# A change to a kernel

A Trainium2 kernel in Tile for eight cores. Each change is traced through the code before it is run; then its result is given, and at the end why.

## The inputs

From the reference program:

~~~python
kernel_name = 'mk_seq_preln_d1_jaxref_r2_0fa339'
~~~

The reference program's inputs, by name, type and shape, before any split over the cores:

~~~text
L0_attn_x: bfloat16 [2, 4096, 512]
L0_attn_ln_gamma: bfloat16 [512]
L0_attn_ln_beta: bfloat16 [512]
L0_attn_W_in: bfloat16 [2048, 512]
L0_attn_conv_w: bfloat16 [1024, 1, 4]
L0_attn_conv_b: bfloat16 [1024]
L0_attn_A_log: bfloat16 [1024, 16]
L0_attn_D_param: bfloat16 [1024]
L0_attn_W_xproj: bfloat16 [33, 1024]
L0_attn_W_dt: bfloat16 [1024, 33]
L0_attn_b_dt: bfloat16 [1024]
L0_attn_W_out: bfloat16 [512, 1024]
L0_ffn_cond: bfloat16 [4, 2048, 256]
L0_ffn_mask: bfloat16 [4, 2048]
L0_ffn_W_shared: bfloat16 [512, 512]
L0_ffn_W_expert: bfloat16 [512, 512]
L0_ffn_W_gate: bfloat16 [512, 7]
L0_ffn_bias: bfloat16 [512]
~~~

## The kernel

This version passes the check below.

~~~python
from concourse import mybir
import concourse.bass as bass
DT = mybir.dt
ALU = mybir.AluOpType
ACTF = mybir.ActivationFunctionType
AX = mybir.AxisListType
BF = DT.bfloat16
FP = DT.float32
T = 512
NCH = 8
NS = 16
EPS = 1e-5
CH4 = ("core_b", "hbm")
def input_shard_spec():
    return {
        "L0_attn_conv_w": (CH4, None, None),
        "L0_attn_conv_b": (CH4,),
        "L0_attn_A_log": (CH4, None),
        "L0_attn_D_param": (CH4,),
        "L0_attn_W_dt": (CH4, None),
        "L0_attn_b_dt": (CH4,),
        "L0_attn_W_xproj": (None, CH4),
        "L0_attn_W_out": (None, CH4),
    }
def kernel(tc, ins, outs):
    nc = tc.nc
    V, S, G, PE = nc.vector, nc.scalar, nc.gpsimd, nc.tensor
    x_in = ins["L0_attn_x"]
    out = outs[0]
    pid = nc.partition_id()
    b = pid // 4
    q = pid % 4
    xgd = [nc.dram_tensor(f"xgd{c}", [8, 128, 512], BF) for c in range(NCH)]
    cd = [nc.dram_tensor(f"cd{c}", [NS, T], BF) for c in range(NCH)]
    og = [nc.dram_tensor(f"og{c}", [8, 128, 512], BF) for c in range(NCH)]
    import contextlib
    with contextlib.ExitStack() as es:
        cp = es.enter_context(tc.tile_pool(name="const", bufs=1))
        pers = es.enter_context(tc.tile_pool(name="pers", bufs=1))
        wk = es.enter_context(tc.tile_pool(name="wk", bufs=2))
        sm = es.enter_context(tc.tile_pool(name="sm", bufs=4))
        ap_ = es.enter_context(tc.tile_pool(name="ap", bufs=4))
        gp = es.enter_context(tc.tile_pool(name="gp", bufs=3))
        psw = es.enter_context(tc.psum_pool(name="psw", bufs=3))
        psy = es.enter_context(tc.psum_pool(name="psy", bufs=2))
        psm = es.enter_context(tc.psum_pool(name="psm", bufs=3))
        rvd = [nc.dram_tensor(f"rvd{c}", [128, 8, 256], BF) for c in range(NCH - 1)]
        rlast = pers.tile([128, 8, 256], BF, name="rlast")
        recv = rvd + [rlast]
        g0 = [pers.tile([128, T], BF, name="g0B"), pers.tile([128, T], BF, name="g0C"), pers.tile([8, T], BF, name="g0D")]
        xpd = [nc.dram_tensor(f"xpd{c}", [8, 33, T], BF) for c in range(NCH)]
        idf = cp.tile([128, 128], FP, name="idf")
        ident = cp.tile([128, 128], BF, name="ident")
        G.memset(idf[:], 1.0)
        G.affine_select(out=idf[:], in_=idf[:], pattern=[[-1, 128]], compare_op=ALU.is_equal,
                        fill=0.0, base=0, channel_multiplier=1)
        V.tensor_copy(out=ident[:], in_=idf[:])
        dmat = cp.tile([128, 129], BF, name="dmat")
        V.memset(dmat[:], 0.0)
        V.tensor_copy(out=dmat[:, 1:129], in_=idf[:])
        V.tensor_sub(out=dmat[:, 0:128], in0=dmat[:, 0:128], in1=ident[:])
        drep = cp.tile([128, 129, NS], BF, name="drep")
        V.tensor_copy(out=drep[:], in_=dmat[:].unsqueeze(2).to_broadcast([128, 129, NS]))
        mhalf = cp.tile([128, 4], FP, name="mhalf")
        V.memset(mhalf[:], -0.5)
        ones1 = cp.tile([1, 128], BF, name="ones1")
        V.memset(ones1[:], 1.0)
        def load(shape, src, name, eng=None, dt=BF):
            t = cp.tile(shape, dt, name=name)
            (eng or nc.sync).dma_start(out=t[:], in_=src)
            return t
        def x_own_tile(t, tok):
            nc.sync.dma_start(out=t, in_=x_in[bass.ds(b, 1), tok, :].rearrange("o p f -> (o p) f"))
        def ln_tiles(xts):
            n = len(xts)
            mv = sm.tile([128, 4, 2], FP, name="mv")
            for i, xt in enumerate(xts):
                st = sm.tile([128, 6], FP, name="bst")
                V.bn_stats(out=st[:], in_=xt[:])
                V.bn_aggr(out=mv[:, i, :], in_=st[:])
            vv = sm.tile([128, 4], FP, name="vv")
            V.tensor_scalar(out=vv[:, 0:n], in0=mv[:, 0:n, 1], scalar1=1.0 + EPS, scalar2=EPS * EPS,
                            op0=ALU.mult, op1=ALU.add)
            rs = sm.tile([128, 4], FP, name="rs")
            G.tensor_tensor(out=rs[:, 0:n], in0=vv[:, 0:n], in1=mhalf[:, 0:n], op=ALU.pow)
            res = []
            for i, xt in enumerate(xts):
                xn = wk.tile([128, 512], BF, name="xn")
                V.tensor_scalar(out=xn[:], in0=xt[:], scalar1=mv[:, i, 0:1], scalar2=rs[:, i:i + 1],
                                op0=ALU.subtract, op1=ALU.mult)
                tp = psm.tile([128, 4, 128], BF, name="tp", tag="mm")
                for k in range(4):
                    PE.transpose(out=tp[:, k, :], in_=xn[:, k * 128:(k + 1) * 128], identity=ident[:])
                res.append(tp)
            return res
        x0 = [wk.tile([128, 512], BF, name="x0", tag="xt", bufs=4) for j in range(4)]
        for j in range(4):
            x_own_tile(x0[j][:], slice(j * 128, (j + 1) * 128))
        win = wk.tile([128, 4, 512], BF, name="win", tag="wnat", bufs=1)
        W_in = ins["L0_attn_W_in"]
        nc.scalar.dma_start(out=win[:, 0:2, :], in_=W_in[bass.ds(q * 256, 256), :].rearrange("(m p) k -> p m k", p=128))
        nc.scalar.dma_start(out=win[:, 2:4, :], in_=W_in[bass.ds(q * 256 + 1024, 256), :].rearrange("(m p) k -> p m k", p=128))
        gam = load([128, 4], ins["L0_attn_ln_gamma"][:].rearrange("(k p) -> p k", p=128), "gam")
        bet = load([128, 4], ins["L0_attn_ln_beta"][:].rearrange("(k p) -> p k", p=128), "bet")
        cw = load([128, 2, 4], ins["L0_attn_conv_w"][:].rearrange("(m p) o k -> p m (o k)", p=128), "cw")
        cb = load([128, 2], ins["L0_attn_conv_b"][:].rearrange("(m p) -> p m", p=128), "cb")
        al = load([128, 2, NS], ins["L0_attn_A_log"][:].rearrange("(m p) n -> p m n", p=128), "al")
        dp = load([128, 2], ins["L0_attn_D_param"][:].rearrange("(m p) -> p m", p=128), "dp")
        wdt = load([128, 2, 33], ins["L0_attn_W_dt"][:].rearrange("(m p) k -> p m k", p=128), "wdt")
        bdt = load([128, 2], ins["L0_attn_b_dt"][:].rearrange("(m p) -> p m", p=128), "bdt")
        wxp = load([33, 256], ins["L0_attn_W_xproj"][:], "wxp")
        wout = load([128, 4, 256], ins["L0_attn_W_out"][:].rearrange("(j p) d -> p j d", p=128), "wout")
        wg = load([128, 4, 7], ins["L0_ffn_W_gate"][:].rearrange("(k p) e -> p k e", p=128), "wg")
        fb = load([1, 512], ins["L0_ffn_bias"][:].rearrange("(o f) -> o f", o=1), "fb")
        def f32(src, shape, name):
            t = cp.tile(shape, FP, name=name)
            V.tensor_copy(out=t[:], in_=src)
            return t
        gamf = f32(gam[:], [128, 4], "gamf")
        cbf = f32(cb[:], [128, 2], "cbf")
        cwf = f32(cw[:], [128, 2, 4], "cwf")
        dpf = f32(dp[:], [128, 2], "dpf")
        bdtf = f32(bdt[:], [128, 2], "bdtf")
        A = cp.tile([128, 2, NS], FP, name="A")
        S.activation(A[:], al[:], ACTF.Exp)
        V.tensor_scalar(out=A[:], in0=A[:], scalar1=-1.0, scalar2=None, op0=ALU.mult)
        Ab = cp.tile([128, 2, NS], FP, name="Ab")
        V.tensor_scalar(out=Ab[:], in0=A[:], scalar1=0.001, scalar2=None, op0=ALU.mult)
        iA = cp.tile([128, 2, NS], FP, name="iA")
        V.tensor_scalar(out=iA[:], in0=A[:], scalar1=1e-8, scalar2=None, op0=ALU.add)
        V.reciprocal(out=iA[:], in_=iA[:])
        iAb = cp.tile([128, 2, NS], BF, name="iAb")
        V.tensor_copy(out=iAb[:], in_=iA[:])
        iAr = cp.tile([128, 2, NS], FP, name="iAr")
        V.tensor_copy(out=iAr[:], in_=iAb[:])
        wt = cp.tile([128, 4, 4, 128], BF, name="wt")
        biasx = cp.tile([128, 4], FP, name="biasx")
        bps = psm.tile([128, 4], FP, name="bps", tag="mm")
        for k in range(4):
            tp = psm.tile([128, 4, 128], BF, name="tp", tag="mm")
            for m in range(4):
                PE.transpose(out=tp[:, m, :], in_=win[:, m, k * 128:(k + 1) * 128], identity=ident[:])
            wraw = wk.tile([128, 4, 128], BF, name="wraw", bufs=1)
            S.copy(wraw[:], tp[:])
            V.tensor_scalar(out=wt[:, k, :, :], in0=wraw[:], scalar1=gamf[:, k:k + 1], scalar2=None, op0=ALU.mult)
            for m in range(4):
                PE.matmul(bps[:, m:m + 1], lhsT=wraw[:, m, :], rhs=bet[:, k:k + 1], start=(k == 0 and m == 0),
                          stop=(k == 3 and m == 3), skip_group_check=True)
        V.tensor_copy(out=biasx[:], in_=bps[:])
        cdg = cp.tile([128, 2, 4, 128], BF, name="cdg")
        idg = cp.tile([128, 2, NS, 128], BF, name="idg")
        for m in range(2):
            for k in range(4):
                V.tensor_scalar(out=cdg[:, m, k, :], in0=ident[:], scalar1=cwf[:, m, k:k + 1], scalar2=None, op0=ALU.mult)
        wxT = cp.tile([128, 2, 33], BF, name="wxT")
        tp = psm.tile([128, 2, 34], BF, name="tpx", tag="mm")
        for m in range(2):
            PE.transpose(out=tp[:, m, 0:33], in_=wxp[:, m * 128:(m + 1) * 128], identity=ident[0:33, 0:33])
        V.tensor_copy(out=wxT[:], in_=tp[:, :, 0:33])
        selF = cp.tile([128, NS], FP, name="selF")
        V.tensor_reduce(out=selF[:], in_=idf[:].rearrange("p (r n) -> p n r", n=NS), axis=AX.X, op=ALU.add)
        bp2 = cp.tile([128, 2], FP, name="bp2")
        V.tensor_reduce(out=bp2[:], in_=idf[:].rearrange("p (h r) -> p h r", h=2), axis=AX.X, op=ALU.add)
        b82 = cp.tile([8, 2], FP, name="b82")
        V.tensor_reduce(out=b82[:], in_=idf[0:8, 0:8].rearrange("p (h r) -> p h r", h=2), axis=AX.X, op=ALU.add)
        pm = cp.tile([128, 1], FP, name="pm")
        V.tensor_copy(out=pm[:], in_=bp2[:, bass.ds(b, 1)])
        pm8 = cp.tile([8, 1], FP, name="pm8")
        V.tensor_copy(out=pm8[:], in_=b82[:, bass.ds(b, 1)])
        sel = cp.tile([128, NS], BF, name="sel")
        V.tensor_scalar(out=sel[:], in0=selF[:], scalar1=pm[:, 0:1], scalar2=None, op0=ALU.mult)
        wdB = cp.tile([128, 2, 128], BF, name="wdB")
        wdC = cp.tile([128, 2, 128], BF, name="wdC")
        wd0 = cp.tile([8, 2, 128], BF, name="wd0")
        for m in range(2):
            for o, dst in ((1, wdB), (17, wdC)):
                rep = wk.tile([128, 8, NS], BF, name="rep", bufs=1)
                V.tensor_copy(out=rep[:], in_=wdt[:, m, o:o + NS].unsqueeze(1).to_broadcast([128, 8, NS]))
                tp = psm.tile([128, 128], BF, name="tpw", tag="mm")
                PE.transpose(out=tp[:], in_=rep[:].rearrange("p r n -> p (r n)"), identity=ident[:])
                V.tensor_scalar(out=dst[:, m, :], in0=tp[:], scalar1=pm[:, 0:1], scalar2=None, op0=ALU.mult)
            rep0 = wk.tile([128, 8], BF, name="rep0")
            V.tensor_copy(out=rep0[:], in_=wdt[:, m, 0:1].to_broadcast([128, 8]))
            tp = psm.tile([8, 128], BF, name="tpw0", tag="mm")
            PE.transpose(out=tp[:], in_=rep0[:], identity=ident[:])
            V.tensor_scalar(out=wd0[:, m, :], in0=tp[:], scalar1=pm8[:, 0:1], scalar2=None, op0=ALU.mult)
        iAT = cp.tile([NS, 2, 128], BF, name="iAT")
        for m in range(2):
            tp = psm.tile([NS, 128], BF, name="tpi", tag="mm")
            PE.transpose(out=tp[:], in_=iAb[:, m, :], identity=ident[:])
            V.tensor_copy(out=iAT[:, m, :], in_=tp[:])
        woT = cp.tile([128, 2, 512], BF, name="woT")
        wsT = cp.tile([128, 4, 512], BF, name="wsT")
        weT = cp.tile([128, 4, 512], BF, name="weT")
        carry = [cp.tile([128, NS], BF, name=f"carry{m}") for m in range(2)]
        def late_weights():
            for m in range(2):
                for n in range(NS):
                    G.tensor_scalar(out=idg[:, m, n, :], in0=ident[:], scalar1=iAr[:, m, n:n + 1], scalar2=0.0,
                                    op0=ALU.mult, op1=ALU.add)
        def ffn_weights():
            for m in range(2):
                tp = psm.tile([128, 4, 128], BF, name="tp", tag="mm")
                for j in range(4):
                    PE.transpose(out=tp[:, j, :], in_=wout[:, j, m * 128:(m + 1) * 128], identity=ident[:])
                S.copy(woT[:, m, :], tp[:].rearrange("p a b -> p (a b)"))
                yield
            for nm, dst in (("L0_ffn_W_shared", wsT), ("L0_ffn_W_expert", weT)):
                src = wk.tile([128, 4, 512], BF, name="wffn", tag="wnat", bufs=1)
                nc.sync.dma_start(out=src[:], in_=ins[nm][:].rearrange("(j p) k -> p j k", p=128))
                for k in range(4):
                    tp = psm.tile([128, 4, 128], BF, name="tp", tag="mm")
                    for j in range(4):
                        PE.transpose(out=tp[:, j, :], in_=src[:, j, k * 128:(k + 1) * 128], identity=ident[:])
                    S.copy(dst[:, k, :], tp[:].rearrange("p a b -> p (a b)"))
                    yield
        cc = es.enter_context(tc.collective(
            replica_groups=[list(range(8))],
            shared_outs=[t[:] for t in recv + g0 + xgd[1:] + xpd[1:] + og], sems=4 * NCH))
        sems = cc.sems
        st = [dict() for _ in range(NCH)]
        def fe0(c):
            d = st[c]
            xt = wk.tile([128, 512], BF, name="xt", tag="xt", bufs=4)
            nc.sync.dma_start(out=xt[:], in_=x_in[bass.ds(b, 1), bass.ds(q * 128 + c * T, 128), :].rearrange("o p f -> (o p) f"))
            yield
            (tp,) = ln_tiles([xt])
            snd = wk.tile([128, 512], BF, name="xsnd", bufs=1)
            S.copy(snd[:], tp[:].rearrange("p a b -> p (a b)"))
            yield
            n = cc.remote_dma_broadcast_einops(xgd[c][:], snd[:], remote_sem=sems[4 * c], repeat="R p f -> S R p f")
            cc.wait_inc(sems[4 * c], n, acquire=[xgd[c][:]])
            xnT = wk.tile([128, 4, 4, 128], BF, name="xnT", bufs=2)
            nc.sync.dma_start(out=xnT[:].rearrange("p j k t -> p j (k t)"),
                              in_=xgd[c][bass.ds(b * 4, 4)].rearrange("j p f -> p j f"))
            d["xnT"] = xnT
            yield
        def fe1(c):
            d = st[c]
            xnT = d["xnT"]
            xpre = wk.tile([128, 2, T + 3], BF, name="xpre", bufs=2)
            d["xpre"] = xpre
            if c == 0:
                V.memset(xpre[:, :, 0:3], 0.0)
            else:
                G.tensor_copy(out=xpre[:, :, 0:3], in_=st[c - 1]["xpre"][:, :, T:T + 3])
            for m in range(2):
                ps = psm.tile([128, T], FP, name="ps_in", tag="mm")
                for k in range(4):
                    PE.matmul(ps[:], lhsT=wt[:, k, m, :], rhs=xnT[:, :, k, :], start=(k == 0), stop=(k == 3))
                S.activation(xpre[:, m, 3:T + 3], ps[:], ACTF.Identity, bias=biasx[:, m:m + 1])
                yield
            xs = wk.tile([128, 2, T], BF, name="xs", bufs=3)
            zs = wk.tile([128, 2, T], BF, name="zs", bufs=3)
            d["xs"], d["zs"] = xs, zs
            for m in range(2):
                ps = psm.tile([128, T], FP, name="ps_cv", tag="mm")
                for k in range(4):
                    PE.matmul(ps[:], lhsT=cdg[:, m, k, :], rhs=xpre[:, m, k:k + T], start=(k == 0), stop=(k == 3))
                S.activation(xs[:, m, :], ps[:], ACTF.Silu, bias=cbf[:, m:m + 1])
            for m in range(2):
                ps = psm.tile([128, T], FP, name="ps_z", tag="mm")
                for k in range(4):
                    PE.matmul(ps[:], lhsT=wt[:, k, 2 + m, :], rhs=xnT[:, :, k, :], start=(k == 0), stop=(k == 3))
                S.activation(zs[:, m, :], ps[:], ACTF.Silu, bias=biasx[:, 2 + m:3 + m])
            yield
            ps = psm.tile([33, T], FP, name="ps_xp", tag="mm")
            for m in range(2):
                PE.matmul(ps[:], lhsT=wxT[:, m, :], rhs=xs[:, m, :], start=(m == 0), stop=(m == 1))
            xpb = wk.tile([33, T], BF, name="xpb", bufs=1)
            S.copy(xpb[:], ps[:])
            sem = sems[4 * c + 1]
            if c == 0:
                d["g"] = g0
                n = 0
                for t, lo, hi in ((g0[0], 1, 17), (g0[1], 17, 33), (g0[2], 0, 1)):
                    n += cc.remote_dma_broadcast_einops(t[:], xpb[lo:hi, :], remote_sem=sem, repeat="R p f -> S (R p) f")
                cc.wait_inc(sem, n, acquire=[t[:] for t in g0])
            else:
                n = cc.remote_dma_broadcast_einops(xpd[c][:], xpb[:], remote_sem=sem, repeat="R p f -> S R p f")
                cc.wait_inc(sem, n, acquire=[xpd[c][:]])
                gb = wk.tile([128, T], BF, name="gb")
                gc = wk.tile([128, T], BF, name="gc")
                gd = wk.tile([8, T], BF, name="gd")
                d["g"] = [gb, gc, gd]
                for r in range(8):
                    nc.sync.dma_start(out=gb[r * 16:r * 16 + 16, :], in_=xpd[c][r, 1:17, :])
                    nc.sync.dma_start(out=gc[r * 16:r * 16 + 16, :], in_=xpd[c][r, 17:33, :])
                nc.sync.dma_start(out=gd[:], in_=xpd[c][:, 0, :])
            yield
            tp = psm.tile([128, 4, 2, 128], BF, name="tp_xT", tag="mm")
            for i in range(4):
                for m in range(2):
                    PE.transpose(out=tp[:, i, m, :], in_=xs[:, m, i * 128:(i + 1) * 128], identity=ident[:])
            xT = wk.tile([128, 4, 2, 128], BF, name="xT", bufs=3)
            S.copy(xT[:], tp[:])
            d["xT"] = xT
            yield
        def fe2(c):
            d = st[c]
            gB, gC, gD = d["g"]
            psc = psm.tile([NS, T], FP, name="ps_c", tag="mm")
            PE.matmul(psc[:], lhsT=sel[:], rhs=gC[:], start=True, stop=True)
            crow = wk.tile([NS, T], BF, name="crow", bufs=1)
            S.copy(crow[:], psc[:])
            nc.sync.dma_start(out=cd[c][:], in_=crow[:])
            d["crow"] = crow
            yield
            dtt = wk.tile([128, 2, T], FP, name="dtt")
            d["dt"] = dtt
            for m in range(2):
                ps = psm.tile([128, T], FP, name="ps_dt", tag="mm")
                PE.matmul(ps[:], lhsT=wdB[:, m, :], rhs=gB[:], start=True, stop=False)
                PE.matmul(ps[:], lhsT=wdC[:, m, :], rhs=gC[:], start=False, stop=False)
                PE.matmul(ps[:], lhsT=wd0[:, m, :], rhs=gD[:], start=False, stop=True)
                S.activation(dtt[:, m, :], ps[:], ACTF.Softplus, bias=bdtf[:, m:m + 1])
            yield
            psb = psm.tile([128, 4, NS], FP, name="ps_bt", tag="mm")
            for i in range(4):
                PE.matmul(psb[:, i, :], lhsT=gB[:, i * 128:(i + 1) * 128], rhs=sel[:], start=True, stop=True,
                          skip_group_check=True)
            bT = wk.tile([128, 4, NS], BF, name="bT")
            V.tensor_copy(out=bT[:], in_=psb[:])
            bd = wk.tile([128, 4, 129, NS], BF, name="bd")
            d["bd"] = bd
            for i in range(4):
                V.tensor_tensor(out=bd[:, i], in0=drep[:], in1=bT[:, i, :].unsqueeze(1).to_broadcast([128, 129, NS]), op=ALU.mult)
                yield
            psb2 = psm.tile([NS, T], FP, name="ps_b", tag="mm")
            PE.matmul(psb2[:], lhsT=sel[:], rhs=gB[:], start=True, stop=True)
            cbp = wk.tile([NS, T], BF, name="cbp", bufs=1)
            V.tensor_tensor(out=cbp[:], in0=psb2[:], in1=crow[:], op=ALU.mult)
            xg = wk.tile([128, 2, T], BF, name="xg")
            d["xg"] = xg
            yield
            for m in range(2):
                ps = psm.tile([128, T], FP, name="ps_g", tag="mm")
                PE.matmul(ps[:], lhsT=iAT[:, m, :], rhs=cbp[:], start=True, stop=True)
                V.scalar_tensor_tensor(out=xg[:, m, :], in0=ps[:], scalar=dpf[:, m:m + 1], in1=d["xs"][:, m, :],
                                       op0=ALU.add, op1=ALU.mult)
                yield
        def load_cbc(c, ng):
            t = wk.tile([128, 4, T], BF, name="cbc", bufs=4)
            nc.sync.dma_start(out=t[:].rearrange("p n t -> p (n t)"),
                              in_=cd[c][ng * 4:ng * 4 + 4, :].rearrange("n t -> (n t)").partition_broadcast(128))
            st[c].setdefault("cbc", {})[ng] = t
        def scan(c, step):
            d = st[c]
            yz = wk.tile([128, 2, T], BF, name="yz")
            d["yz"] = yz
            for m in range(2):
                yp = psy.tile([128, T], FP, name="yp")
                for ng in range(4):
                    if m == 0 and c == 0:
                        load_cbc(c, ng)
                    if m == 1 and c + 1 < NCH:
                        pass
                    gt = gp.tile([128, 4, T], BF, name="gt")
                    for k in range(4):
                        n = ng * 4 + k
                        wp = psw.tile([128, T], FP, name="wp")
                        for i in range(4):
                            w = 129 if i < 3 else 128
                            PE.matmul(wp[:, i * 128:i * 128 + w], lhsT=d["xT"][:, i, m, :], rhs=d["bd"][:, i, 0:w, n],
                                      start=(i == 0), stop=(i == 3 and c == 0), skip_group_check=True)
                        if c > 0:
                            p = st[c - 1]
                            PE.matmul(wp[:, 0:1], lhsT=p["xT"][:, 3, m, :], rhs=p["bd"][:, 3, 128:129, n],
                                      start=False, stop=True, skip_group_check=True)
                        a = ap_.tile([128, T], FP, name="a")
                        S.activation(a[:], d["dt"][:, m, :], ACTF.Exp, scale=A[:, m, n:n + 1], bias=Ab[:, m, n:n + 1])
                        V.tensor_tensor_scan(out=gt[:, k, :], data0=wp[:], data1=a[:],
                                             initial=(0.0 if c == 0 else carry[m][:, n:n + 1]), op0=ALU.add, op1=ALU.mult)
                        step()
                    if c < NCH - 1:
                        G.tensor_copy(out=carry[m][:, ng * 4:ng * 4 + 4], in_=gt[:, :, T - 1])
                    cg = gp.tile([128, 4, T], BF, name="cg", bufs=2)
                    G.tensor_tensor(out=cg[:], in0=gt[:], in1=d["cbc"][ng][:], op=ALU.mult)
                    for k in range(4):
                        n = ng * 4 + k
                        PE.matmul(yp[:], lhsT=idg[:, m, n, :], rhs=cg[:, k, :], start=(n == 0), stop=False)
                PE.matmul(yp[:], lhsT=ident[:], rhs=d["xg"][:, m, :], start=False, stop=True)
                V.tensor_tensor(out=yz[:, m, :], in0=yp[:], in1=d["zs"][:, m, :], op=ALU.mult)
            if c + 1 < NCH:
                for ng in range(4):
                    load_cbc(c + 1, ng)
        def be1(c):
            d = st[c]
            snd = wk.tile([128, 8, 4, 64], BF, name="snd", bufs=1)
            for j in range(4):
                ps = psm.tile([128, T], FP, name="ps_o", tag="mm")
                for m in range(2):
                    PE.matmul(ps[:], lhsT=woT[:, m, j * 128:(j + 1) * 128], rhs=d["yz"][:, m, :], start=(m == 0), stop=(m == 1))
                S.copy(snd[:, :, j, :], ps[:].rearrange("p (s t) -> p s t", s=8))
                yield
            n = cc.remote_dma_broadcast_einops(recv[c][:], snd[:].rearrange("p s j t -> p s (j t)"), remote_sem=sems[4 * c + 2],
                                               rearrange="R p S f -> S p R f")
            cc.wait_inc(sems[4 * c + 2], n, acquire=[recv[c][:]])
            yield
        def be2(c):
            xr = wk.tile([128, 512], BF, name="xr", bufs=1)
            for h in range(2):
                nc.sync.dma_start(out=xr[h * 64:(h + 1) * 64, :], in_=x_in[h, bass.ds(pid * 64 + c * T, 64), :])
            yield
            ps = psm.tile([128, 512], FP, name="ps_x2", tag="mm")
            PE.matmul(ps[:], lhsT=ident[:], rhs=xr[:], start=True, stop=False, skip_group_check=True)
            if c < NCH - 1:
                rt = wk.tile([128, 8, 256], BF, name="rt", bufs=1)
                nc.sync.dma_start(out=rt[:], in_=recv[c][:])
            else:
                rt = rlast
            rv = rt[:].rearrange("p r (j t) -> p r j t", j=4)
            for h in range(2):
                for r in range(4):
                    for j in range(4):
                        PE.matmul(ps[h * 64:(h + 1) * 64, j * 128:(j + 1) * 128], lhsT=rv[:, h * 4 + r, j, :], rhs=ident[:],
                                  start=False, stop=(h == 1 and r == 3 and j == 3), skip_group_check=True)
            x2 = wk.tile([128, 512], BF, name="x2")
            s1 = sm.tile([128, 1], FP, name="s1")
            S.activation(x2[:], ps[:], ACTF.Identity, accum_out=s1[:])
            nmu = sm.tile([128, 1], FP, name="nmu")
            G.tensor_scalar(out=nmu[:], in0=s1[:], scalar1=-1.0 / 512, scalar2=0.0, op0=ALU.mult, op1=ALU.add)
            jk = wk.tile([128, 512], BF, name="jk", bufs=1)
            s2 = sm.tile([128, 1], FP, name="s2")
            S.activation(jk[:], ps[:], ACTF.Square, bias=nmu[:], accum_out=s2[:])
            vv = sm.tile([128, 1], FP, name="vv2")
            G.tensor_scalar(out=vv[:], in0=s2[:], scalar1=1.0 / 512, scalar2=EPS, op0=ALU.mult, op1=ALU.add)
            rs = sm.tile([128, 1], FP, name="rs2")
            G.tensor_tensor(out=rs[:], in0=vv[:], in1=mhalf[:, 0:1], op=ALU.pow)
            nb = sm.tile([128, 1], FP, name="nb")
            G.tensor_tensor(out=nb[:], in0=rs[:], in1=nmu[:], op=ALU.mult)
            yield
            xf = wk.tile([128, 512], BF, name="xf", bufs=1)
            S.activation(xf[:], ps[:], ACTF.Identity, bias=nb[:], scale=rs[:])
            tp = psm.tile([128, 4, 128], BF, name="tp", tag="mm")
            for k in range(4):
                PE.transpose(out=tp[:, k, :], in_=xf[:, k * 128:(k + 1) * 128], identity=ident[:])
            xfT = wk.tile([128, 4, 128], BF, name="xfT", bufs=1)
            S.copy(xfT[:], tp[:])
            yield
            pg = psm.tile([128, 7], FP, name="ps_gate", tag="mm")
            for k in range(4):
                PE.matmul(pg[:], lhsT=xfT[:, k, :], rhs=wg[:, k, :], start=(k == 0), stop=(k == 3))
            lg = sm.tile([128, 8], FP, name="lg")
            V.memset(lg[:, 7:8], -3.0e38)
            V.tensor_copy(out=lg[:, 0:7], in_=pg[:])
            m8 = sm.tile([128, 8], FP, name="m8")
            V.max(out=m8[:], in_=lg[:])
            nm = sm.tile([128, 1], FP, name="nm")
            V.tensor_scalar(out=nm[:], in0=m8[:, 0:1], scalar1=-1.0, scalar2=None, op0=ALU.mult)
            e2 = sm.tile([128, 2], FP, name="e2")
            S.activation(e2[:], m8[:, 0:2], ACTF.Exp, bias=nm[:])
            den = sm.tile([128, 1], FP, name="den")
            V.tensor_add(out=den[:], in0=e2[:, 0:1], in1=e2[:, 1:2])
            V.reciprocal(out=den[:], in_=den[:])
            ew = sm.tile([128, 2], FP, name="ew")
            V.tensor_scalar(out=ew[:], in0=e2[:], scalar1=den[:, 0:1], scalar2=None, op0=ALU.mult)
            wsum = sm.tile([128, 1], FP, name="wsum")
            V.tensor_add(out=wsum[:], in0=ew[:, 0:1], in1=ew[:, 1:2])
            yield
            p1 = psm.tile([128, 512], FP, name="ps_sh", tag="mm")
            for k in range(4):
                PE.matmul(p1[:], lhsT=xfT[:, k, :], rhs=wsT[:, k, :], start=(k == 0), stop=False)
            PE.matmul(p1[:], lhsT=ones1[:], rhs=fb[:], start=False, stop=False)
            PE.matmul(p1[:], lhsT=ident[:], rhs=x2[:], start=False, stop=True)
            sh = wk.tile([128, 512], FP, name="sh", bufs=1)
            S.copy(sh[:], p1[:])
            p2 = psm.tile([128, 512], FP, name="ps_ex", tag="mm")
            for k in range(4):
                PE.matmul(p2[:], lhsT=xfT[:, k, :], rhs=weT[:, k, :], start=(k == 0), stop=(k == 3))
            ot = wk.tile([128, 512], BF, name="ot")
            V.scalar_tensor_tensor(out=ot[:], in0=p2[:], scalar=wsum[:, 0:1], in1=sh[:], op0=ALU.mult, op1=ALU.add)
            yield
            n = cc.remote_dma_broadcast_einops(og[c][:], ot[:], remote_sem=sems[4 * c + 3], repeat="R p f -> S R p f")
            cc.wait_inc(sems[4 * c + 3], n, acquire=[og[c][:]])
            for h in range(2):
                nc.sync.dma_start(out=out[h, c * T:(c + 1) * T, :].rearrange("(r p) f -> r p f", r=8),
                                  in_=og[c][:, h * 64:(h + 1) * 64, :])
            yield
        def run(g):
            for _ in g:
                pass
        tps = ln_tiles(x0)
        xnT0 = wk.tile([128, 4, 4, 128], BF, name="xnT", bufs=2)
        for j in range(4):
            S.copy(xnT0[:, j], tps[j][:])
        st[0]["xnT"] = xnT0
        run(fe1(0))
        late_weights()
        run(fe0(1))
        run(fe2(0))
        run(fe1(1))
        run(fe0(2))
        for c in range(NCH):
            bg = []
            if c == 0:
                bg.append(ffn_weights())
            if c > 0:
                bg.append(be1(c - 1))
            if c + 1 < NCH:
                bg.append(fe2(c + 1))
            if c + 2 < NCH:
                bg.append(fe1(c + 2))
            if c > 0:
                bg.append(be2(c - 1))
            if c + 3 < NCH:
                bg.append(fe0(c + 3))
            def step():
                while bg:
                    try:
                        next(bg[0])
                        return
                    except StopIteration:
                        bg.pop(0)
            scan(c, step)
            while bg:
                step()
        run(be1(NCH - 1))
        run(be2(NCH - 1))
~~~

## The check

Each version is built for the chip and then run in the instruction-level simulator with its race detector on. The run must end, and the outputs must be finite and agree with the reference within bounds. A version can fail by a data race, a semaphore race, a deadlock, NaN or inf, wrong values, a read of memory that it has not written, or a refusal by the build. The simulator fills memory that was never written with NaN and refuses most reads of bytes that still belong to an earlier tile. Tile gives a tile its slot at its first write; tiles of one tag take their slots in the order in which the code first writes them, while other ready work may be reordered; a deadlock over slots is found when the kernel is built.

## Change 1, to the kernel above

~~~diff
--- before.py
+++ after.py
@@ -39,14 +39,13 @@
         pers = es.enter_context(tc.tile_pool(name="pers", bufs=1))
         wk = es.enter_context(tc.tile_pool(name="wk", bufs=2))
         sm = es.enter_context(tc.tile_pool(name="sm", bufs=4))
-        ap_ = es.enter_context(tc.tile_pool(name="ap", bufs=4))
+        ap_ = es.enter_context(tc.tile_pool(name="ap", bufs=7))
         gp = es.enter_context(tc.tile_pool(name="gp", bufs=3))
         psw = es.enter_context(tc.psum_pool(name="psw", bufs=3))
         psy = es.enter_context(tc.psum_pool(name="psy", bufs=2))
         psm = es.enter_context(tc.psum_pool(name="psm", bufs=3))
-        rvd = [nc.dram_tensor(f"rvd{c}", [128, 8, 256], BF) for c in range(NCH - 1)]
-        rlast = pers.tile([128, 8, 256], BF, name="rlast")
-        recv = rvd + [rlast]
+        rvd = [nc.dram_tensor(f"rvd{c}", [128, 8, 256], BF) for c in range(NCH)]
+        recv = rvd
         g0 = [pers.tile([128, T], BF, name="g0B"), pers.tile([128, T], BF, name="g0C"), pers.tile([8, T], BF, name="g0D")]
         xpd = [nc.dram_tensor(f"xpd{c}", [8, 33, T], BF) for c in range(NCH)]
         idf = cp.tile([128, 128], FP, name="idf")
@@ -196,8 +195,7 @@
         def late_weights():
             for m in range(2):
                 for n in range(NS):
-                    G.tensor_scalar(out=idg[:, m, n, :], in0=ident[:], scalar1=iAr[:, m, n:n + 1], scalar2=0.0,
-                                    op0=ALU.mult, op1=ALU.add)
+                    V.tensor_scalar(out=idg[:, m, n, :], in0=ident[:], scalar1=iAr[:, m, n:n + 1], scalar2=None, op0=ALU.mult)
         def ffn_weights():
             for m in range(2):
                 tp = psm.tile([128, 4, 128], BF, name="tp", tag="mm")
@@ -225,9 +223,9 @@
             nc.sync.dma_start(out=xt[:], in_=x_in[bass.ds(b, 1), bass.ds(q * 128 + c * T, 128), :].rearrange("o p f -> (o p) f"))
             yield
             (tp,) = ln_tiles([xt])
+            yield
             snd = wk.tile([128, 512], BF, name="xsnd", bufs=1)
             S.copy(snd[:], tp[:].rearrange("p a b -> p (a b)"))
-            yield
             n = cc.remote_dma_broadcast_einops(xgd[c][:], snd[:], remote_sem=sems[4 * c], repeat="R p f -> S R p f")
             cc.wait_inc(sems[4 * c], n, acquire=[xgd[c][:]])
             xnT = wk.tile([128, 4, 4, 128], BF, name="xnT", bufs=2)
@@ -235,7 +233,7 @@
                               in_=xgd[c][bass.ds(b * 4, 4)].rearrange("j p f -> p j f"))
             d["xnT"] = xnT
             yield
-        def fe1(c):
+        def in_proj_x(c):
             d = st[c]
             xnT = d["xnT"]
             xpre = wk.tile([128, 2, T + 3], BF, name="xpre", bufs=2)
@@ -243,30 +241,76 @@
             if c == 0:
                 V.memset(xpre[:, :, 0:3], 0.0)
             else:
-                G.tensor_copy(out=xpre[:, :, 0:3], in_=st[c - 1]["xpre"][:, :, T:T + 3])
+                S.copy(xpre[:, :, 0:3], st[c - 1]["xpre"][:, :, T:T + 3])
             for m in range(2):
                 ps = psm.tile([128, T], FP, name="ps_in", tag="mm")
                 for k in range(4):
                     PE.matmul(ps[:], lhsT=wt[:, k, m, :], rhs=xnT[:, :, k, :], start=(k == 0), stop=(k == 3))
+                yield
                 S.activation(xpre[:, m, 3:T + 3], ps[:], ACTF.Identity, bias=biasx[:, m:m + 1])
-                yield
-            xs = wk.tile([128, 2, T], BF, name="xs", bufs=3)
-            zs = wk.tile([128, 2, T], BF, name="zs", bufs=3)
-            d["xs"], d["zs"] = xs, zs
-            for m in range(2):
-                ps = psm.tile([128, T], FP, name="ps_cv", tag="mm")
-                for k in range(4):
-                    PE.matmul(ps[:], lhsT=cdg[:, m, k, :], rhs=xpre[:, m, k:k + T], start=(k == 0), stop=(k == 3))
-                S.activation(xs[:, m, :], ps[:], ACTF.Silu, bias=cbf[:, m:m + 1])
-            for m in range(2):
-                ps = psm.tile([128, T], FP, name="ps_z", tag="mm")
-                for k in range(4):
-                    PE.matmul(ps[:], lhsT=wt[:, k, 2 + m, :], rhs=xnT[:, :, k, :], start=(k == 0), stop=(k == 3))
-                S.activation(zs[:, m, :], ps[:], ACTF.Silu, bias=biasx[:, 2 + m:3 + m])
-            yield
+            yield
+        def act_group(c1, c2):
+            jobs = []
+            if c1 is not None:
+                d1 = st[c1]
+                dtt = wk.tile([128, 2, T], FP, name="dtt")
+                d1["dt"] = dtt
+                gB, gC, gD = d1["g"]
+                def mk_dt(m):
+                    def pe():
+                        ps = psm.tile([128, T], FP, name="ps_dt", tag="mm")
+                        PE.matmul(ps[:], lhsT=wdB[:, m, :], rhs=gB[:], start=True, stop=False)
+                        PE.matmul(ps[:], lhsT=wdC[:, m, :], rhs=gC[:], start=False, stop=False)
+                        PE.matmul(ps[:], lhsT=wd0[:, m, :], rhs=gD[:], start=False, stop=True)
+                        return ps
+                    def act(ps):
+                        S.activation(dtt[:, m, :], ps[:], ACTF.Softplus, bias=bdtf[:, m:m + 1])
+                        V.tensor_scalar(out=dtt[:, m, :], in0=dtt[:, m, :], scalar1=0.001, scalar2=None, op0=ALU.add)
+                    return pe, act
+                jobs += [mk_dt(0), mk_dt(1)]
+            if c2 is not None:
+                d2 = st[c2]
+                xs = wk.tile([128, 2, T], BF, name="xs", bufs=3)
+                zs = wk.tile([128, 2, T], BF, name="zs", bufs=4)
+                d2["xs"], d2["zs"] = xs, zs
+                def mk_cv(m):
+                    def pe():
+                        ps = psm.tile([128, T], FP, name="ps_cv", tag="mm")
+                        for k in range(4):
+                            PE.matmul(ps[:], lhsT=cdg[:, m, k, :], rhs=d2["xpre"][:, m, k:k + T], start=(k == 0), stop=(k == 3))
+                        return ps
+                    def act(ps):
+                        S.activation(xs[:, m, :], ps[:], ACTF.Silu, bias=cbf[:, m:m + 1])
+                    return pe, act
+                def mk_z(m):
+                    def pe():
+                        ps = psm.tile([128, T], FP, name="ps_z", tag="mm")
+                        for k in range(4):
+                            PE.matmul(ps[:], lhsT=wt[:, k, 2 + m, :], rhs=d2["xnT"][:, :, k, :], start=(k == 0), stop=(k == 3))
+                        return ps
+                    def act(ps):
+                        S.activation(zs[:, m, :], ps[:], ACTF.Silu, bias=biasx[:, 2 + m:3 + m])
+                    return pe, act
+                jobs += [mk_cv(0), mk_cv(1), mk_z(0), mk_z(1)]
+            fl = []
+            na = 0
+            for i, (pe, act) in enumerate(jobs):
+                fl.append(pe())
+                if len(fl) - na == 3:
+                    jobs[na][1](fl[na])
+                    na += 1
+                yield "hold" if na else None
+            while na < len(jobs):
+                jobs[na][1](fl[na])
+                na += 1
+            yield
+        def xproj(c):
+            d = st[c]
+            xs = d["xs"]
             ps = psm.tile([33, T], FP, name="ps_xp", tag="mm")
             for m in range(2):
                 PE.matmul(ps[:], lhsT=wxT[:, m, :], rhs=xs[:, m, :], start=(m == 0), stop=(m == 1))
+            yield
             xpb = wk.tile([33, T], BF, name="xpb", bufs=1)
             S.copy(xpb[:], ps[:])
             sem = sems[4 * c + 1]
@@ -288,10 +332,14 @@
                     nc.sync.dma_start(out=gc[r * 16:r * 16 + 16, :], in_=xpd[c][r, 17:33, :])
                 nc.sync.dma_start(out=gd[:], in_=xpd[c][:, 0, :])
             yield
+        def x_tr(c):
+            d = st[c]
+            xs = d["xs"]
             tp = psm.tile([128, 4, 2, 128], BF, name="tp_xT", tag="mm")
             for i in range(4):
                 for m in range(2):
                     PE.transpose(out=tp[:, i, m, :], in_=xs[:, m, i * 128:(i + 1) * 128], identity=ident[:])
+            yield
             xT = wk.tile([128, 4, 2, 128], BF, name="xT", bufs=3)
             S.copy(xT[:], tp[:])
             d["xT"] = xT
@@ -301,33 +349,33 @@
             gB, gC, gD = d["g"]
             psc = psm.tile([NS, T], FP, name="ps_c", tag="mm")
             PE.matmul(psc[:], lhsT=sel[:], rhs=gC[:], start=True, stop=True)
-            crow = wk.tile([NS, T], BF, name="crow", bufs=1)
-            S.copy(crow[:], psc[:])
-            nc.sync.dma_start(out=cd[c][:], in_=crow[:])
-            d["crow"] = crow
-            yield
-            dtt = wk.tile([128, 2, T], FP, name="dtt")
-            d["dt"] = dtt
-            for m in range(2):
-                ps = psm.tile([128, T], FP, name="ps_dt", tag="mm")
-                PE.matmul(ps[:], lhsT=wdB[:, m, :], rhs=gB[:], start=True, stop=False)
-                PE.matmul(ps[:], lhsT=wdC[:, m, :], rhs=gC[:], start=False, stop=False)
-                PE.matmul(ps[:], lhsT=wd0[:, m, :], rhs=gD[:], start=False, stop=True)
-                S.activation(dtt[:, m, :], ps[:], ACTF.Softplus, bias=bdtf[:, m:m + 1])
-            yield
             psb = psm.tile([128, 4, NS], FP, name="ps_bt", tag="mm")
             for i in range(4):
                 PE.matmul(psb[:, i, :], lhsT=gB[:, i * 128:(i + 1) * 128], rhs=sel[:], start=True, stop=True,
                           skip_group_check=True)
+            yield
+            crow = wk.tile([NS, T], BF, name="crow", bufs=1)
+            S.copy(crow[:], psc[:])
+            nc.sync.dma_start(out=cd[c][:], in_=crow[:])
             bT = wk.tile([128, 4, NS], BF, name="bT")
             V.tensor_copy(out=bT[:], in_=psb[:])
+            d["crow"] = crow
+            yield
+            bl = wk.tile([128, NS], BF, name="bl", bufs=3)
+            V.tensor_tensor(out=bl[:], in0=drep[:, 128, :], in1=bT[:, 3, :], op=ALU.mult)
+            d["bl"] = bl
             bd = wk.tile([128, 4, 129, NS], BF, name="bd")
             d["bd"] = bd
             for i in range(4):
                 V.tensor_tensor(out=bd[:, i], in0=drep[:], in1=bT[:, i, :].unsqueeze(1).to_broadcast([128, 129, NS]), op=ALU.mult)
                 yield
+        def fe3(c):
+            d = st[c]
+            gB = d["g"][0]
             psb2 = psm.tile([NS, T], FP, name="ps_b", tag="mm")
             PE.matmul(psb2[:], lhsT=sel[:], rhs=gB[:], start=True, stop=True)
+            yield
+            crow = d["crow"]
             cbp = wk.tile([NS, T], BF, name="cbp", bufs=1)
             V.tensor_tensor(out=cbp[:], in0=psb2[:], in1=crow[:], op=ALU.mult)
             xg = wk.tile([128, 2, T], BF, name="xg")
@@ -336,54 +384,67 @@
             for m in range(2):
                 ps = psm.tile([128, T], FP, name="ps_g", tag="mm")
                 PE.matmul(ps[:], lhsT=iAT[:, m, :], rhs=cbp[:], start=True, stop=True)
+                yield
                 V.scalar_tensor_tensor(out=xg[:, m, :], in0=ps[:], scalar=dpf[:, m:m + 1], in1=d["xs"][:, m, :],
                                        op0=ALU.add, op1=ALU.mult)
-                yield
         def load_cbc(c, ng):
-            t = wk.tile([128, 4, T], BF, name="cbc", bufs=4)
+            t = wk.tile([128, 4, T], BF, name="cbc", bufs=3)
             nc.sync.dma_start(out=t[:].rearrange("p n t -> p (n t)"),
                               in_=cd[c][ng * 4:ng * 4 + 4, :].rearrange("n t -> (n t)").partition_broadcast(128))
             st[c].setdefault("cbc", {})[ng] = t
-        def scan(c, step):
-            d = st[c]
-            yz = wk.tile([128, 2, T], BF, name="yz")
-            d["yz"] = yz
-            for m in range(2):
-                yp = psy.tile([128, T], FP, name="yp")
-                for ng in range(4):
-                    if m == 0 and c == 0:
-                        load_cbc(c, ng)
-                    if m == 1 and c + 1 < NCH:
-                        pass
-                    gt = gp.tile([128, 4, T], BF, name="gt")
-                    for k in range(4):
-                        n = ng * 4 + k
-                        wp = psw.tile([128, T], FP, name="wp")
-                        for i in range(4):
-                            w = 129 if i < 3 else 128
-                            PE.matmul(wp[:, i * 128:i * 128 + w], lhsT=d["xT"][:, i, m, :], rhs=d["bd"][:, i, 0:w, n],
-                                      start=(i == 0), stop=(i == 3 and c == 0), skip_group_check=True)
-                        if c > 0:
-                            p = st[c - 1]
-                            PE.matmul(wp[:, 0:1], lhsT=p["xT"][:, 3, m, :], rhs=p["bd"][:, 3, 128:129, n],
-                                      start=False, stop=True, skip_group_check=True)
-                        a = ap_.tile([128, T], FP, name="a")
-                        S.activation(a[:], d["dt"][:, m, :], ACTF.Exp, scale=A[:, m, n:n + 1], bias=Ab[:, m, n:n + 1])
-                        V.tensor_tensor_scan(out=gt[:, k, :], data0=wp[:], data1=a[:],
-                                             initial=(0.0 if c == 0 else carry[m][:, n:n + 1]), op0=ALU.add, op1=ALU.mult)
-                        step()
-                    if c < NCH - 1:
-                        G.tensor_copy(out=carry[m][:, ng * 4:ng * 4 + 4], in_=gt[:, :, T - 1])
-                    cg = gp.tile([128, 4, T], BF, name="cg", bufs=2)
-                    G.tensor_tensor(out=cg[:], in0=gt[:], in1=d["cbc"][ng][:], op=ALU.mult)
-                    for k in range(4):
-                        n = ng * 4 + k
-                        PE.matmul(yp[:], lhsT=idg[:, m, n, :], rhs=cg[:, k, :], start=(n == 0), stop=False)
+        SL = [(c, ng, m, k) for c in range(NCH) for ng in range(4) for m in range(2) for k in range(4)]
+        NSL = len(SL)
+        LA, LW, LAG = 6, 2, 8
+        at, wps, gts, cgs = {}, {}, {}, {}
+        def emit_a(s):
+            c, ng, m, k = SL[s]
+            n = ng * 4 + k
+            a = ap_.tile([128, T], FP, name="a")
+            S.activation(a[:], st[c]["dt"][:, m, :], ACTF.Exp, scale=A[:, m, n:n + 1])
+            at[s] = a
+        def emit_w(s):
+            c, ng, m, k = SL[s]
+            n = ng * 4 + k
+            d = st[c]
+            wp = psw.tile([128, T], FP, name="wp")
+            for i in range(4):
+                w = 129 if i < 3 else 128
+                PE.matmul(wp[:, i * 128:i * 128 + w], lhsT=d["xT"][:, i, m, :], rhs=d["bd"][:, i, 0:w, n],
+                          start=(i == 0), stop=(i == 3 and c == 0), skip_group_check=True)
+            if c > 0:
+                p = st[c - 1]
+                PE.matmul(wp[:, 0:1], lhsT=p["xT"][:, 3, m, :], rhs=p["bl"][:, n:n + 1],
+                          start=False, stop=True, skip_group_check=True)
+            wps[s] = wp
+        def emit_scan(s):
+            c, ng, m, k = SL[s]
+            n = ng * 4 + k
+            g = s // 4
+            if k == 0:
+                gts[g] = gp.tile([128, 4, T], BF, name="gt")
+            gt = gts[g]
+            V.tensor_tensor_scan(out=gt[:, k, :], data0=wps.pop(s)[:], data1=at.pop(s)[:],
+                                 initial=(0.0 if c == 0 else carry[m][:, n:n + 1]), op0=ALU.add, op1=ALU.mult)
+            if k == 3:
+                if c < NCH - 1:
+                    G.tensor_copy(out=carry[m][:, ng * 4:ng * 4 + 4], in_=gt[:, :, T - 1])
+                cg = gp.tile([128, 4, T], BF, name="cg", bufs=2)
+                G.tensor_tensor(out=cg[:], in0=gt[:], in1=st[c]["cbc"][ng][:], op=ALU.mult)
+                cgs[g] = cg
+                del gts[g]
+        def emit_y(s):
+            c, ng, m, k = SL[s]
+            n = ng * 4 + k
+            d = st[c]
+            if n == 0:
+                d[("yp", m)] = psy.tile([128, T], FP, name=f"yp{m}", bufs=1)
+                if m == 0:
+                    d["yz"] = wk.tile([128, 2, T], BF, name="yz")
+            yp = d[("yp", m)]
+            PE.matmul(yp[:], lhsT=idg[:, m, n, :], rhs=cgs[s // 4][:, k, :], start=(n == 0), stop=False)
+            if n == NS - 1:
                 PE.matmul(yp[:], lhsT=ident[:], rhs=d["xg"][:, m, :], start=False, stop=True)
-                V.tensor_tensor(out=yz[:, m, :], in0=yp[:], in1=d["zs"][:, m, :], op=ALU.mult)
-            if c + 1 < NCH:
-                for ng in range(4):
-                    load_cbc(c + 1, ng)
+                V.tensor_tensor(out=d["yz"][:, m, :], in0=yp[:], in1=d["zs"][:, m, :], op=ALU.mult)
         def be1(c):
             d = st[c]
             snd = wk.tile([128, 8, 4, 64], BF, name="snd", bufs=1)
@@ -404,11 +465,8 @@
             yield
             ps = psm.tile([128, 512], FP, name="ps_x2", tag="mm")
             PE.matmul(ps[:], lhsT=ident[:], rhs=xr[:], start=True, stop=False, skip_group_check=True)
-            if c < NCH - 1:
-                rt = wk.tile([128, 8, 256], BF, name="rt", bufs=1)
-                nc.sync.dma_start(out=rt[:], in_=recv[c][:])
-            else:
-                rt = rlast
+            rt = wk.tile([128, 8, 256], BF, name="rt", bufs=1)
+            nc.sync.dma_start(out=rt[:], in_=recv[c][:])
             rv = rt[:].rearrange("p r (j t) -> p r j t", j=4)
             for h in range(2):
                 for r in range(4):
@@ -480,40 +538,80 @@
         def run(g):
             for _ in g:
                 pass
+        es.enter_context(tc.manual_schedule(engines={mybir.EngineType.PE, mybir.EngineType.Activation,
+                                                     mybir.EngineType.DVE, mybir.EngineType.Pool}))
         tps = ln_tiles(x0)
         xnT0 = wk.tile([128, 4, 4, 128], BF, name="xnT", bufs=2)
         for j in range(4):
             S.copy(xnT0[:, j], tps[j][:])
         st[0]["xnT"] = xnT0
-        run(fe1(0))
+        run(in_proj_x(0))
+        run(act_group(None, 0))
+        run(xproj(0))
         late_weights()
         run(fe0(1))
         run(fe2(0))
-        run(fe1(1))
+        run(fe3(0))
+        for ng in range(3):
+            load_cbc(0, ng)
+        run(in_proj_x(1))
+        run(act_group(0, 1))
+        run(xproj(1))
+        run(x_tr(0))
         run(fe0(2))
+        def chain(*gs):
+            for g in gs:
+                if g is not None:
+                    yield from g
+        cur = [0]
+        def until(j):
+            while cur[0] < j:
+                yield
+        next_a = next_w = 0
         for c in range(NCH):
-            bg = []
-            if c == 0:
-                bg.append(ffn_weights())
-            if c > 0:
-                bg.append(be1(c - 1))
-            if c + 1 < NCH:
-                bg.append(fe2(c + 1))
-            if c + 2 < NCH:
-                bg.append(fe1(c + 2))
-            if c > 0:
-                bg.append(be2(c - 1))
-            if c + 3 < NCH:
-                bg.append(fe0(c + 3))
-            def step():
-                while bg:
-                    try:
-                        next(bg[0])
-                        return
-                    except StopIteration:
-                        bg.pop(0)
-            scan(c, step)
-            while bg:
-                step()
+            p1 = c + 1 < NCH
+            p2 = c + 2 < NCH
+            bg = chain(ffn_weights() if c == 0 else None,
+                       fe2(c + 1) if p1 else None,
+                       x_tr(c + 1) if p1 else None,
+                       in_proj_x(c + 2) if p2 else None,
+                       until(9),
+                       be1(c - 1) if c > 0 else None,
+                       fe3(c + 1) if p1 else None,
+                       act_group(c + 1 if p1 else None, c + 2 if p2 else None) if p1 else None,
+                       xproj(c + 2) if p2 else None,
+                       be2(c - 1) if c > 0 else None,
+                       fe0(c + 3) if c + 3 < NCH else None)
+            hold = False
+            done = False
+            for j in range(32):
+                s = c * 32 + j
+                cur[0] = j
+                while next_w < NSL and next_w <= s + LW and (next_w // 32 == c or j >= 32 - LW):
+                    emit_w(next_w)
+                    next_w += 1
+                if not hold or next_a <= s:
+                    while next_a < NSL and next_a <= s + LA:
+                        emit_a(next_a)
+                        next_a += 1
+                for _ in range(2 if j % 2 else 1):
+                    if not done:
+                        try:
+                            hold = next(bg) == "hold"
+                        except StopIteration:
+                            done = True
+                            hold = False
+                emit_scan(s)
+                if j % 8 == 7:
+                    nxt = c * 4 + j // 8 + 3
+                    if nxt < NCH * 4:
+                        load_cbc(nxt // 4, nxt % 4)
+                if s >= LAG:
+                    emit_y(s - LAG)
+            if not done:
+                print("bg left over", c)
+                run(bg)
+        for s in range(NSL - LAG, NSL):
+            emit_y(s)
         run(be1(NCH - 1))
         run(be2(NCH - 1))
~~~

### Trace

1. Hunks in order.
 - Pools: `ap_` bufs 4→7; `rlast` (SBUF, 4096 B) is removed and `rvd` grows to 8 DRAM tensors, with `recv = rvd`.
 - `late_weights`: the `idg` writes move from G to V.
 - `fe0`: a yield moves ahead of the `xsnd` copy.
 - `fe1` is split into `in_proj_x`, `act_group`, `xproj` and `x_tr`; `zs` bufs 3→4; `dtt` moves into `act_group` and gains an in-place +0.001.
 - `fe2` is split into `fe2` and `fe3`; new tile `bl`, 3 bufs.
 - `cbc` bufs 4→3. `scan` becomes `emit_a`, `emit_w`, `emit_scan` and `emit_y`; the Exp loses `bias=Ab`; PSUM tiles become `yp0` and `yp1`, 1 buf each.
 - `be2` always loads `rt`.
 - Driver: `manual_schedule` over PE, Activation, DVE and Pool, plus a slice loop with `chain` and `until(9)`.

2. Space in bytes per partition. PSUM: `psw` 3, `yp0`+`yp1` 2, `psm` 3, which is 8 banks. SBUF growth: `a` +3·2048, `zs` +2048, `bl` 3·32 = 96, less `rlast` 4096 and `cbc` 4096. The net is +96. Rough total with 32-byte rounding: const 37376, pers 3072, wk 135104, sm 2176, ap 14336, gp 20480, sum 212544. The limit is about 212,800. It fits by about 250 bytes, though any hidden builder allocation would narrow that.

3. Arithmetic changes. Old: exp(A·dt + 0.001·A). New: dt+0.001 is stored, then exp(A·dt). These are equal, and only `emit_a` reads `dt`. `bl` = `drep[:,128]*bT[:,3]` is what `bd[:,3,128]` held. The boundary matmul `rhs=p["bl"][:, n:n + 1]` is [128,1], with lhsT [128,128]. Same values.

4. Does every `dt` exist before `emit_a` runs six slices ahead? At j=26 it reads `st[c+1]["dt"]`. Steps finished after iteration j: (j+1)+floor((j+1)/2).
 - For c=0: ffn 10, fe2 6, x_tr 2, in_proj_x 3, fe3 4 = 25. `act_group` does its second act at its fourth yield, step 29, reached in j=19.
 - For a middle c: 11 steps, then `until(9)` idles until j=9. be1 takes j 9–11 and fe3 takes j 12–14. The dt acts come at j=16 and j=17.
 - For c=6: two jobs only, so the trailing `while na` loop acts on both, also before 26. For c=7 `act_group` is absent and `NSL` bounds the lookahead.
 The key exists and is written in each case.

5. Can `hold` starve a scan? `if not hold or next_a <= s` emits slice s before `emit_scan(s)`. So `at.pop(s)` is present. At most a(s)..a(s+6) are alive, 7 tiles for 7 slots. `wp` holds s..s+2, three for three.

6. `emit_w` reaches chunk c+1 at j=30. It needs `xT`, `bd` and, for later chunks, the previous chunk's `bl`. For c=0, x_tr(1) ends at step 18, j=11 or 12; for later c by j=5. `xT` for chunk 0 is made before the loop. Closed.

7. Rotations.
 - `bd` (2): bd[c+1] replaces bd[c-1], whose last `emit_w` is in chunk c-1, because the boundary now reads `bl`.
 - `xT` (3): xT[c+1] replaces xT[c-2], last used as boundary in chunk c-1.
 - `bl` (3): the same.
 - `dtt` (2): replaces dt[c-1], finished.
 - `xs` (3): xs[c+2] replaces xs[c-1], whose fe3 ran in chunk c-2.
 - `zs` (4): zs[c+2] replaces zs[c-2], whose last read is at j=7 of chunk c-1.
 - `gb`/`gc`/`gd` (2): g[c+2] replaces g[c], last read by act_group in chunk c-1.
 - `xnT` (2): fe0(c+3) replaces xnT[c+1], consumed in chunk c-1.
 - `crow` (1): fe3(c) precedes fe2(c+1).
 No replacement waits on a later chunk.

8. `cbc`. Tiles 0..2 are loaded after fe2(0) stored `cd[0]`. At j=7 of c=0, nxt=3 takes tile 0's slot; its two reads (m=0 at j=3, m=1 at j=7) are already emitted. At j=15, nxt=4 reads `cd[1]`: fe2(1) stores it at step 12, j=7. The last load is nxt=31. The DRAM write precedes the read in trace order.

9. `cg` has 2 slots and lag 8. cg for group g+2 is written at s=4g+11 inside `emit_scan`, while the last reader of cg g is `emit_y(4g+3)`, emitted after it in that iteration. Does this forward wait close a cycle under fixed engine order? Pool waits for PE. Everything ahead of that matmul on PE was emitted earlier: `emit_w` up to 4g+13 needs scan 4g+10, whose `gt` slot needs Pool's multiply for group g-1, already past. No PE predecessor needs cg g+2. It is a delay, not a cycle.

10. Another forward wait: `ln_tiles(x0)` makes four `tp` tiles in three `mm` slots before the copies. PE's fourth waits for `S.copy(xnT0[:, 0], tps[0][:])`, and Activation reaches that copy with nothing waiting on the fourth. V's third `xn` waits only on the first transposes. It drains.

11. `psm` under the new yields. `chain` runs one generator at a time. `act_group` holds three `ps`, and act(na) is emitted before the next pe(). fe2 holds two. be2 holds `ps`, then `tp`, later `p1` and `p2`. Never four unreleased ahead of their reader.

12. `yp`. `yp0` of chunk c ends at slice 27 and is evacuated there; the next chunk's first matmul on it is slice 32. `yp0` and `yp1` interleave by groups of four, but are separate tiles, hence separate banks. The Trainium skill's PSUM page says a start flag clears the bits of its bank and quadrants only, so neither clears the other. `xg` of chunk c was written in chunk c-1 (or by `run(fe3(0))`).

13. Does be1(c-1) see a complete `yz`? Slice 31 of chunk c-1 is emitted at j=7 of chunk c, and `until(9)` blocks be1 until j=9. For the last chunk the tail `emit_y` loop runs before `run(be1(NCH - 1))`. Closed.

14. Collectives. `sems[4*c+i]` stay distinct per chunk and kind. `rvd7` enters `shared_outs` through `recv`, and `acquire=[recv[c][:]]` covers the `rt` load. Each send still precedes its wait, and all cores run the same order, so fixed Pool order adds no cross-core cycle. The engine that carries `wait_inc` is left out.

15. Operands. `S.copy` of the xpre halo is SBUF to SBUF. V takes one PSUM input in the scan and in the `yz` multiply. No Pool operand is in PSUM; Pool reads `gt`, `cbc` and `carry`. PE reads `bl` from SBUF. All legal.

16. Weighing. No fault was found. The riskiest new access is the Pool `cg` write whose slot is released by a later-emitted PE matmul; it closes because `emit_y(s - LAG)` follows in the same iteration and needs only cg g. The remaining risk is the tight SBUF total and the builder's handling of forward slot waits in the fixed order. The forecast is a pass.

Verdict before the run: it passes the check (chance of passing: 77 in 100).

### Result

The version passed the check.

## Why change 1 passed

A near version deadlocked:

~~~text
concourse.bass_interp.DeadlockException: Deadlock detected!
Tile bd_1231 (needed by I-1232, InstTensorTensor from kernel.py::365) is waiting for a slot of tag 'bd' (without tag= or offset=, a tile's tag is its name) of pool 'wk' (bufs=2); all of that tag's slots are held by bd_511, bd_826.
Tile a_1241 (needed by I-1242, InstActivation from kernel.py::391) is waiting for a slot of tag 'a' (without tag= or offset=, a tile's tag is its name) of pool 'ap' (bufs=7); all of that tag's slots are held by a_1147, a_1159, a_1169, a_1179, a_1189, a_1204, a_1222.
[cut]
~~~

From that version to this one (the hunks that bear on the fault; 7 others are left out):

~~~diff
--- before.py
+++ after.py
@@ -357,7 +360,9 @@
             bT = wk.tile([128, 4, NS], BF, name="bT")
             V.tensor_copy(out=bT[:], in_=psb[:])
-            psb2 = psm.tile([NS, T], FP, name="ps_b", tag="mm")
-            PE.matmul(psb2[:], lhsT=sel[:], rhs=gB[:], start=True, stop=True)
-            yield
+            d["crow"] = crow
+            yield
+            bl = wk.tile([128, NS], BF, name="bl", bufs=3)
+            V.tensor_tensor(out=bl[:], in0=drep[:, 128, :], in1=bT[:, 3, :], op=ALU.mult)
+            d["bl"] = bl
             bd = wk.tile([128, 4, 129, NS], BF, name="bd")
             d["bd"] = bd
@@ -402,5 +414,5 @@
             if c > 0:
                 p = st[c - 1]
-                PE.matmul(wp[:, 0:1], lhsT=p["xT"][:, 3, m, :], rhs=p["bd"][:, 3, 128:129, n],
+                PE.matmul(wp[:, 0:1], lhsT=p["xT"][:, 3, m, :], rhs=p["bl"][:, n:n + 1],
                           start=False, stop=True, skip_group_check=True)
             wps[s] = wp
~~~

The place most likely to break is the `bd` rotation. `bd` has two slots, and `fe2(c + 1)` writes `bd[c+1]` into the slot of `bd[c-1]` early in chunk c. Under `manual_schedule` the engines keep the written order, so no reader of `bd[c-1]` may depend on work that V holds behind that write.

In this version the boundary matmul of chunk c reads `rhs=p["bl"][:, n:n + 1]`. `bl` is a separate three-slot copy, made by `V.tensor_tensor(out=bl[:], in0=drep[:, 128, :], in1=bT[:, 3, :], op=ALU.mult)`. The last read of `bd[c-1]` is then chunk c-1's own `emit_w`, already issued.

The near version read `p["bd"][:, 3, 128:129, n]`. Every slice of chunk c, through its last, then read `bd[c-1]`, while V had to write `bd[c+1]` first. V waits for the slot; scans queued behind that write on V cannot run; `wp` and `a` slots stay held; PE cannot reach the remaining boundary matmuls.

The message shows this: `bd_1231` waits while `bd_511` and `bd_826` hold both slots, and `a_1241` finds all seven `a` slots held. The cut part hides the rest of the cycle; the PE link is read from the code, where each `wp` slot is freed by a scan on V. The rule comes from the message and the code: a slot's last reader must not depend on work queued behind the slot's next writer. Being written later is not enough to deadlock: the `cg` reader of step 9 is, and it passed.

On a chip. No chip run of this version is shown, and a pass in the simulator leaves that open.

The trace in hindsight. The forecast was right, and step 7 decided it: "the boundary now reads `bl`" is the link whose absence deadlocked the near version.

Step 13, recounted, stands: `emit_y` for slice 31 of chunk c-1 comes at j=7 of chunk c, and `until(9)` keeps be1 back until j=9.

Step 15 is false in one detail: Pool does not read `carry`. `G.tensor_copy(out=carry[m][:, ng * 4:ng * 4 + 4], in_=gt[:, :, T - 1])` writes it, and V's scan reads it as `initial`. `carry` is in SBUF, so the conclusion that no Pool operand is in PSUM stands. 

Step 2's margin of about 250 bytes is settled only as far as the build accepted it; step 9's forward wait and step 10's fourth `tp` are settled as no deadlock. Step 14 left the engine of `wait_inc` open: by default it executes nothing and holds no engine, so it cannot block Pool's order.

To carry over. When a kernel fixes engine order and software-pipelines across chunks, find for each rotating tag the last reader of the old tile, boundary reads from the next chunk included, and check that it does not depend on work queued behind the write that reuses its slot.
